# Softplus input gate of the sequence stage: the negated absolute value moves from the Vector engine to the Scalar engine, with new semaphores and a new Vector order

A Trainium2 kernel in raw Bass, reviewed for correctness before it was run.

## The reference

~~~python
import numpy as np
import jax
import jax.numpy as jnp
def _softmax(x, axis=-1):
    return jax.nn.softmax(x, axis=axis)
def _gelu(x):
    return jax.nn.gelu(x, approximate=True)
def _silu(x):
    return jax.nn.silu(x)
def _sigmoid(x):
    return jax.nn.sigmoid(x)
def _layernorm(x, axis=-1, eps=1e-05):
    m = jnp.mean(x, axis=axis, keepdims=True)
    v = jnp.var(x, axis=axis, keepdims=True)
    return (x - m) / jnp.sqrt(v + eps)
def _scatter_add(tgt, idx, src, axis=0):
    return tgt.at[idx].add(src)
def _segment_sum(src, seg, n):
    return jax.ops.segment_sum(src, seg, n)
kernel_name = 'mk_adaln_attn_ffn_d1_seqx_r4_05c4d5'
def setup_inputs(seed: int=0):
    np.random.seed(seed)
    _w = jnp.asarray
    def _rec_inputs():
        import jax
        import jax.numpy as jnp
        _rk = jax.random.key(seed)
        x = -0.0001538 + 1 * jax.random.normal(jax.random.fold_in(_rk, 1), (2, 1024, 256), jnp.float32)
        _lenS = 1024 - jax.random.randint(jax.random.fold_in(_rk, 7), (2,), 0, max(1, 1024 // 4) + 1, jnp.int32)
        _lenS2 = 1024 - jax.random.randint(jax.random.fold_in(_rk, 8), (2,), 0, max(1, 1024 // 4) + 1, jnp.int32)
        cond_1024 = 0.00782532 + 1.00527 * jax.random.normal(jax.random.fold_in(_rk, 11), (2, 256), jnp.float32)
        return (x, cond_1024)
    x, cond_1024 = _rec_inputs()
    def _L0_cond_setup():
        import jax, jax.numpy as jnp
        import numpy as np
        NUM_EXPERTS = 4
        TOP_K = 2
        key = jax.random.key(seed)
        ks = jax.random.split(key, 16)
        B, L, D, E, H = (8, 192, 256, NUM_EXPERTS, 1024)
        s = 0.02
        return {'context_c': jax.random.normal(ks[0], (B, L, D), jnp.float32), 'time_cond': jax.random.normal(ks[1], (B, D), jnp.float32), 'gate_w': jax.random.normal(ks[2], (3 * D, E), jnp.float32) * s, 'gate_b': jnp.zeros((E,), jnp.float32), 'time_w': jax.random.normal(ks[3], (D, 2 * E), jnp.float32) * s, 'time_b': jnp.zeros((2 * E,), jnp.float32), 'ew1': jax.random.normal(ks[4], (E, D, H), jnp.float32) * s, 'eb1': jnp.zeros((E, H), jnp.float32), 'ew2': jax.random.normal(ks[5], (E, H, D), jnp.float32) * s, 'eb2': jnp.zeros((E, D), jnp.float32), 'sw1': jax.random.normal(ks[6], (D, H), jnp.float32) * s, 'sb1': jnp.zeros((H,), jnp.float32), 'sw2': jax.random.normal(ks[7], (H, D), jnp.float32) * s, 'sb2': jnp.zeros((D,), jnp.float32)}
    _L0_cond_all = _L0_cond_setup()
    _L0_cond_in = {k: v for k, v in _L0_cond_all.items() if k in ('gate_w', 'gate_b', 'time_w', 'time_b', 'ew1', 'eb1', 'ew2', 'eb2', 'sw1', 'sb1', 'sw2', 'sb2')}
    del _L0_cond_all
    def _L0_attn_setup():
        import jax, jax.numpy as jnp
        import numpy as np
        H = 16
        RMS_EPS = 1.1920928955078125e-07
        NORM_EPS = 1e-12
        def _rms_norm(t):
            ms = jnp.mean(t * t, axis=-1, keepdims=True)
            return t * jax.lax.rsqrt(ms + RMS_EPS)
        key = jax.random.key(seed)
        k1, k2, k3 = jax.random.split(key, 3)
        B, N, C = (2, 512, 256)
        x = jax.random.normal(k1, (B, N, C), dtype=jnp.float32)
        w_qkv = jax.random.normal(k2, (3 * C, C), dtype=jnp.float32) * C ** (-0.5)
        w_proj = jax.random.normal(k3, (C, C), dtype=jnp.float32) * C ** (-0.5)
        return {'x': x, 'w_qkv': w_qkv, 'w_proj': w_proj}
    _L0_attn_all = _L0_attn_setup()
    _L0_attn_in = {k: v for k, v in _L0_attn_all.items() if k in ('w_qkv', 'w_proj')}
    del _L0_attn_all
    def _L0_cond2_setup():
        import jax, jax.numpy as jnp
        import numpy as np
        key = jax.random.key(seed)
        ks = jax.random.split(key, 8)
        B, L, D, N, K = (4, 1024, 256, 64, 4)
        return {'x': jax.random.normal(ks[0], (B, L, D), dtype=jnp.float32), 'conv_w': jax.random.normal(ks[1], (K, 1, D), dtype=jnp.float32) * 0.1, 'conv_b': jnp.zeros((D,), dtype=jnp.float32), 'Wp': jax.random.normal(ks[2], (D, 2 * N), dtype=jnp.float32) * (1.0 / np.sqrt(D)), 'bp': jnp.zeros((2 * N,), dtype=jnp.float32), 'Ws': jax.random.normal(ks[3], (D, N), dtype=jnp.float32) * (1.0 / np.sqrt(D)), 'bs': jnp.zeros((N,), dtype=jnp.float32), 'A_log': jax.random.normal(ks[4], (N,), dtype=jnp.float32) * 0.02, 'dt_log': jax.random.normal(ks[5], (N,), dtype=jnp.float32) * 0.02, 'Wo': jax.random.normal(ks[6], (N, D), dtype=jnp.float32) * (1.0 / np.sqrt(N)), 'bo': jnp.zeros((D,), dtype=jnp.float32)}
    _L0_cond2_all = _L0_cond2_setup()
    _L0_cond2_in = {k: v for k, v in _L0_cond2_all.items() if k in ('conv_b', 'Wp', 'bp', 'Ws', 'bs', 'A_log', 'dt_log', 'Wo', 'bo')}
    del _L0_cond2_all
    def _L0_ffn_setup():
        import jax, jax.numpy as jnp
        import numpy as np
        B, S, H, FFN, E = (2, 512, 256, 1024, 8)
        key = jax.random.key(seed)
        k0, k1, k2, k3 = jax.random.split(key, 4)
        return {'hidden_states': jax.random.normal(k0, (B, S, H), dtype=jnp.float32), 'Wr': jax.random.normal(k1, (H, E), dtype=jnp.float32) * 0.02, 'br': jnp.zeros((E,), dtype=jnp.float32), 'W1': jax.random.normal(k2, (E, H, FFN), dtype=jnp.float32) * 0.02, 'W2': jax.random.normal(k3, (E, FFN, H), dtype=jnp.float32) * 0.02}
    _L0_ffn_all = _L0_ffn_setup()
    _L0_ffn_in = {k: v for k, v in _L0_ffn_all.items() if k in ('Wr', 'br', 'W1', 'W2')}
    del _L0_ffn_all
    return {'x': x, 'cond_1024': cond_1024, 'L0_cond_gate_w': _L0_cond_in['gate_w'], 'L0_cond_gate_b': _L0_cond_in['gate_b'], 'L0_cond_time_w': _L0_cond_in['time_w'], 'L0_cond_time_b': _L0_cond_in['time_b'], 'L0_cond_ew1': _L0_cond_in['ew1'], 'L0_cond_eb1': _L0_cond_in['eb1'], 'L0_cond_ew2': _L0_cond_in['ew2'], 'L0_cond_eb2': _L0_cond_in['eb2'], 'L0_cond_sw1': _L0_cond_in['sw1'], 'L0_cond_sb1': _L0_cond_in['sb1'], 'L0_cond_sw2': _L0_cond_in['sw2'], 'L0_cond_sb2': _L0_cond_in['sb2'], 'L0_attn_w_qkv': _L0_attn_in['w_qkv'], 'L0_attn_w_proj': _L0_attn_in['w_proj'], 'L0_cond2_conv_b': _L0_cond2_in['conv_b'], 'L0_cond2_Wp': _L0_cond2_in['Wp'], 'L0_cond2_bp': _L0_cond2_in['bp'], 'L0_cond2_Ws': _L0_cond2_in['Ws'], 'L0_cond2_bs': _L0_cond2_in['bs'], 'L0_cond2_A_log': _L0_cond2_in['A_log'], 'L0_cond2_dt_log': _L0_cond2_in['dt_log'], 'L0_cond2_Wo': _L0_cond2_in['Wo'], 'L0_cond2_bo': _L0_cond2_in['bo'], 'L0_ffn_Wr': _L0_ffn_in['Wr'], 'L0_ffn_br': _L0_ffn_in['br'], 'L0_ffn_W1': _L0_ffn_in['W1'], 'L0_ffn_W2': _L0_ffn_in['W2']}
def reference(x, cond_1024, L0_cond_gate_w, L0_cond_gate_b, L0_cond_time_w, L0_cond_time_b, L0_cond_ew1, L0_cond_eb1, L0_cond_ew2, L0_cond_eb2, L0_cond_sw1, L0_cond_sb1, L0_cond_sw2, L0_cond_sb2, L0_attn_w_qkv, L0_attn_w_proj, L0_cond2_conv_b, L0_cond2_Wp, L0_cond2_bp, L0_cond2_Ws, L0_cond2_bs, L0_cond2_A_log, L0_cond2_dt_log, L0_cond2_Wo, L0_cond2_bo, L0_ffn_Wr, L0_ffn_br, L0_ffn_W1, L0_ffn_W2):
    import jax
    import jax.numpy as jnp
    def _L0_cond_ref(context_c, time_cond, gate_w, gate_b, time_w, time_b, ew1, eb1, ew2, eb2, sw1, sb1, sw2, sb2):
        import jax, jax.numpy as jnp
        import numpy as np
        NUM_EXPERTS = 4
        TOP_K = 2
        B, L, D = context_c.shape
        E, K = (NUM_EXPERTS, TOP_K)
        L_head = L_wrist = L // 3
        head = context_c[:, :L_head]
        wrist = context_c[:, L_head:L_head + L_wrist]
        proprio = context_c[:, L_head + L_wrist:]
        full_agg = context_c.mean(axis=1)
        hp_agg = jnp.concatenate([head, proprio], axis=1).mean(axis=1)
        wp_agg = jnp.concatenate([wrist, proprio], axis=1).mean(axis=1)
        gate_in = jnp.concatenate([full_agg, hp_agg, wp_agg], axis=-1)
        gate_logits = gate_in @ gate_w + gate_b
        mod = jax.nn.silu(time_cond) @ time_w + time_b
        scale, shift = jnp.split(mod, 2, axis=-1)
        gate_logits = gate_logits * (1.0 + scale) + shift
        gate_scores = jax.nn.softmax(gate_logits, axis=-1)
        topk_w, topk_i = jax.lax.top_k(gate_scores, K)
        topk_w = topk_w / (topk_w.sum(axis=-1, keepdims=True) + 1e-08)
        onehot = (topk_i[..., None] == jnp.arange(E)[None, None, :]).astype(context_c.dtype)
        w_be = jnp.sum(topk_w[..., None] * onehot, axis=1)
        mask = np.ones((E, L), dtype=np.float32)
        mask[1, L_head:L_head + L_wrist] = 0.0
        mask[2, :L_head] = 0.0
        mask = jnp.asarray(mask)
        out = jnp.zeros_like(context_c)
        for e in range(E):
            h = jax.nn.gelu(context_c @ ew1[e] + eb1[e], approximate=True)
            y = h @ ew2[e] + eb2[e]
            out = out + w_be[:, e][:, None, None] * mask[e][None, :, None] * y
        shared = jax.nn.gelu(context_c @ sw1 + sb1, approximate=True) @ sw2 + sb2
        return out + shared
    def _L0_attn_ref(x, w_qkv, w_proj):
        import jax, jax.numpy as jnp
        import numpy as np
        H = 16
        RMS_EPS = 1.1920928955078125e-07
        NORM_EPS = 1e-12
        def _rms_norm(t):
            ms = jnp.mean(t * t, axis=-1, keepdims=True)
            return t * jax.lax.rsqrt(ms + RMS_EPS)
        B, N, C = x.shape
        D = C // H
        scale = D ** (-0.5)
        qkv = x @ w_qkv.T
        qkv = qkv.reshape(B, N, 3, H, D)
        q = qkv[:, :, 0].transpose(0, 2, 1, 3)
        k = qkv[:, :, 1].transpose(0, 2, 1, 3)
        v = qkv[:, :, 2].transpose(0, 2, 1, 3)
        q = _rms_norm(q)
        k = _rms_norm(k)
        attn = jnp.einsum('bhnd,bhmd->bhnm', q, k) * scale
        attn = jax.nn.softmax(attn, axis=-1)
        y = jnp.einsum('bhnm,bhmd->bhnd', attn, v)
        vnorm = jnp.linalg.norm(v, axis=-1, keepdims=True)
        Vn = v / jnp.maximum(vnorm, NORM_EPS)
        y = y - jnp.sum(y * Vn, axis=-1, keepdims=True) * Vn
        out = y.transpose(0, 2, 1, 3).reshape(B, N, C)
        return out @ w_proj.T
    def _L0_cond2_ref(x, conv_w, conv_b, Wp, bp, Ws, bs, A_log, dt_log, Wo, bo):
        import jax, jax.numpy as jnp
        import numpy as np
        B, L, D = x.shape
        K = conv_w.shape[0]
        N = Ws.shape[1]
        x_pad = jnp.pad(x, ((0, 0), (K - 1, 0), (0, 0)))
        conv = conv_b + sum((x_pad[:, k:k + L, :] * conv_w[k, 0] for k in range(K)))
        proj = conv @ Wp + bp
        B_t = jax.nn.softplus(proj[..., :N])
        C_t = jnp.tanh(proj[..., N:])
        u = x @ Ws + bs
        A = -jax.nn.softplus(A_log)
        dt = jax.nn.softplus(dt_log)
        decay = 1.0 + dt * A
        def step(state, inputs):
            u_t, b_t, c_t = inputs
            state = decay * state + dt * b_t * u_t
            return (state, c_t * state)
        init = jnp.zeros((B, N), dtype=x.dtype)
        xs = tuple((jnp.swapaxes(a, 0, 1) for a in (u, B_t, C_t)))
        _, ys = jax.lax.scan(step, init, xs, unroll=4)
        y = jnp.swapaxes(ys, 0, 1)
        return y @ Wo + bo
    def _L0_ffn_ref(hidden_states, Wr, br, W1, W2):
        import jax, jax.numpy as jnp
        import numpy as np
        B, S, H, FFN, E = (2, 512, 256, 1024, 8)
        b, s, h = hidden_states.shape
        x = hidden_states.reshape(-1, h)
        route = jax.nn.sigmoid(x @ Wr + br)
        max_prob = jnp.max(route, axis=1, keepdims=True)
        max_ind = jnp.argmax(route, axis=1)
        out = jnp.zeros_like(x)
        n_experts = Wr.shape[1]
        for e in range(n_experts):
            mask = (max_ind == e)[:, None].astype(x.dtype)
            y = jax.nn.gelu(x @ W1[e], approximate=False) @ W2[e]
            out = out + mask * y
        out = out * max_prob
        return out.reshape(b, s, h)
    x = x + _L0_attn_ref(_L0_cond_ref(x, cond_1024, L0_cond_gate_w, L0_cond_gate_b, L0_cond_time_w, L0_cond_time_b, L0_cond_ew1, L0_cond_eb1, L0_cond_ew2, L0_cond_eb2, L0_cond_sw1, L0_cond_sb1, L0_cond_sw2, L0_cond_sb2), L0_attn_w_qkv, L0_attn_w_proj)
    x = x + _L0_ffn_ref(_L0_cond2_ref(x, cond_1024[:, None, :], L0_cond2_conv_b, L0_cond2_Wp, L0_cond2_bp, L0_cond2_Ws, L0_cond2_bs, L0_cond2_A_log, L0_cond2_dt_log, L0_cond2_Wo, L0_cond2_bo), L0_ffn_Wr, L0_ffn_br, L0_ffn_W1, L0_ffn_W2)
    return x
_drawn_inputs = setup_inputs
def setup_inputs(seed=0):
    import zlib
    import numpy as np
    out = dict(_drawn_inputs(seed))
    spreads = {'L0_cond_gate_b': (0.0, 2.0),
     'L0_cond_time_b': (0.0, 0.8),
     'L0_cond_eb1': (0.0, 0.552),
     'L0_cond_eb2': (0.0, 0.1),
     'L0_cond_sb1': (0.0, 0.368),
     'L0_cond_sb2': (0.0, 0.1),
     'L0_cond2_conv_b': (0.0, 0.484),
     'L0_cond2_bp': (0.0, 0.495),
     'L0_cond2_bs': (0.0, 0.376),
     'L0_cond2_bo': (0.0, 0.397),
     'L0_ffn_br': (0.0, 0.1)}
    factors = {'L0_cond_gate_w': 64.0,
     'L0_cond2_A_log': 22.126,
     'L0_cond2_dt_log': 8.0,
     'L0_cond_time_w': 6.092}
    for name, (base, spread) in spreads.items():
        noise = np.random.default_rng([zlib.crc32(name.encode()), seed]).standard_normal(out[name].shape)
        drawn = base * np.exp(spread * noise) if base else spread * noise
        out[name] = jnp.asarray(drawn.astype(out[name].dtype))
    for name, factor in factors.items():
        out[name] = (out[name] * factor).astype(out[name].dtype)
    return out
~~~

## The kernel before

This version passed the check below.

Parts that the change does not touch are left out, as marked.

~~~python
from contextlib import ExitStack
import concourse.bass as bass
from concourse import mybir
F32 = mybir.dt.float32
F32R = mybir.dt.float32r
BF16 = mybir.dt.bfloat16
I32 = mybir.dt.int32
ALU = mybir.AluOpType
ACT = mybir.ActivationFunctionType
AX = mybir.AxisListType.X
P = 128
NB, L, C = 2, 1024, 256
CK = C // P
T = NB * L
LT = L // P
TT = T // P
FF = 1024
FC = FF // P
NE, TOPK = 4, 2
STEPS = NB * (1 + TOPK)
QUADS = STEPS * FC // 4
QB = QUADS // NB
H, D = 16, 16
HG = 4
GROUPS = NB * H // HG
VW = 32
N = 64
RE = 8
TILES = (T - RE) // P + RE
TW = TILES + TILES % 2
L3 = L // 3
REGION = [(0, L3), (L3, 2 * L3), (2 * L3, L)]
CUTS = [[(max(a, 512 * t) - 512 * t, min(z, 512 * t + 512) - 512 * t, r)
         for r, (a, z) in enumerate(REGION) if max(a, 512 * t) < min(z, 512 * t + 512)] for t in range(2)]
Q_PART = (0, 0, 1)
K_PART = (0, 1, 0)
TERMS = len(Q_PART)
LANE = 64
STACKED = TERMS * D
LOADS = 2 * TERMS
UNITS = HG * LT
QK_AT = [(1, 15), (1, 23), (2, 15), (2, 23)]
VALUES_AFTER = [2 * v + 6 for v in range(13)] + [31, 33, 35]
FIRST_VALUES_AFTER = [7, 8] + VALUES_AFTER[2:]
TURN_AFTER = [4, 5]
EARLY = 7
RMS_EPS = 1.1920928955078125e-07
NORM_EPS = 1e-12
def layer_kernel(nc, a, out):
    with ExitStack() as ctx:
        def sem(name):
            return ctx.enter_context(nc.semaphore(name))
        base = -(-nc.sbuf_base // 64) * 64
        ARENA = 204 * 1024
        ctx.enter_context(nc.sbuf_tensor("arena", [P, ARENA // 4], F32))
# ... lines 56 to 82 left out
        convb_col = sb("convb_col", [P, CK], F32)
        bp_b = sb("bp_b", [P, 1], F32)
        bp_c = sb("bp_c", [P, 1], F32)
        bs_col = sb("bs_col", [P, 1], F32)
# ... lines 87 to 101 left out
        tri = sb("tri", [P, P], F32)
        ones = sb("ones", [P, P], F32)
        scan_keep = sb("scan_keep", [P, RE, TT], F32)
        iota_e = sb("iota_e", [P, RE], F32)
# ... lines 106 to 125 left out
        token_s = sb("token_s", [P, TILES], I32)
        act_warm = sb("act_warm", [1, 1], F32)
        prob_s = sb("prob_s", [P, TILES], F32)
        tile_i = sb("tile_i", [P, TILES], I32)
# ... lines 130 to 181 left out
        WE = 16384
# ... lines 183 to 193 left out
        at = [split_at + 16384]
        gate_b = sb("gate_b", [P, L], F32, at)
        gate_e = sb("gate_e", [P, L], F32, at)
        gate_c = sb("gate_c", [P, L], F32, at)
        seq_u = sb("seq_u", [P, L], F32, at)
# ... lines 199 to 230 left out
        psum = ctx.enter_context(nc.psum_tensor("psum", [P, 8, 512], F32))
# ... lines 232 to 243 left out
        parts_d = nc.dram_tensor("parts_d", [NB, 4, 2, P, L], F32).ap()
        x3_d = nc.dram_tensor("x3_d", [T, C], F32).ap()
        x2_d = nc.dram_tensor("x2_d", [T, C], F32).ap()
# ... lines 247 to 283 left out
        y_split = sem("y_split")
        qkv_made = sem("qkv_made")
        qkv_out = sem("qkv_out")
        squared = [sem(f"squared{b}") for b in range(NB)]
        summed = sem("summed")
        norm_step = sem("norm_step")
        var_made = sem("var_made")
        rooted = sem("rooted")
        normed = sem("normed")
        turned = sem("turned")
        turned_b = sem("turned_b")
        part_step = sem("part_step")
        part_hi = sem("part_hi")
        part_lo = sem("part_lo")
        parts_out = [sem(f"parts_out{i}") for i in range(2)]
        stack_in = [sem(f"stack_in{i}") for i in range(2)]
        v_ready = sem("v_ready")
        v_base = sem("v_base")
        scored = sem("scored")
        exp_done = sem("exp_done")
        av_done = sem("av_done")
        yT_out = sem("yT_out")
        y_turned = sem("y_turned")
        y_read = sem("y_read")
        post_step = sem("post_step")
        ctx_done = sem("ctx_done")
        ctx_turned = sem("ctx_turned")
        ctxT_out = sem("ctxT_out")
        proj_made = sem("proj_made")
        x2_done = sem("x2_done")
        x2_turned = sem("x2_turned")
        x2T_out = sem("x2T_out")
        conv_done = sem("conv_done")
        seq_made = sem("seq_made")
        seq_step = sem("seq_step")
        second_u = sem("second_u")
        decay_step = sem("decay_step")
        decay_e = sem("decay_e")
        neg_abs = sem("neg_abs")
        soft_log = sem("soft_log")
        soft_exp = sem("soft_exp")
        tanh_done = sem("tanh_done")
        state_out = sem("state_out")
        wo_turned = sem("wo_turned")
        wo_out = sem("wo_out")
        wowr_made = sem("wowr_made")
        wowr_out = sem("wowr_out")
        wowr_base = sem("wowr_base")
        bo_ready = sem("bo_ready")
        bo_spread = sem("bo_spread")
        x3_made = sem("x3_made")
        x3_out = sem("x3_out")
        logits_made = sem("logits_made")
        logits_out = sem("logits_out")
        route_done = sem("route_done")
        onehot_done = sem("onehot_done")
        ranks_made = sem("ranks_made")
        rstep = sem("rstep")
        slots_done = sem("slots_done")
        lanes_made = sem("lanes_made")
        tokens_made = sem("tokens_made")
        probs_hot = sem("probs_hot")
        probs_made = sem("probs_made")
        probs_known = sem("probs_known")
        tokens_known = sem("tokens_known")
        x3_stored = sem("x3_stored")
        expert_in = [sem(f"expert_in{e}") for e in range(RE)]
        xs_in = [sem(f"xs_in{i}") for i in range(2)]
        xs_turned = sem("xs_turned")
        x_hi_out = sem("x_hi_out")
        x_lo_out = sem("x_lo_out")
        w1_hi = sem("w1_hi")
        w1_split = sem("w1_split")
        w1_used = sem("w1_used")
        w2_hi = sem("w2_hi")
        w2_split = sem("w2_split")
        w2_used = sem("w2_used")
# ... lines 361 to 377 left out
        CONSTS = 6
# ... lines 379 to 387 left out
        for b in range(NB):
            late_consts += [(wo_sb[half[b], :], a["Wo"]), (bp_b[half[b], :], one(a["bp"][0:N])),
                            (bp_c[half[b], :], one(a["bp"][N:2 * N])), (bs_col[half[b], :], one(a["bs"])),
                            (decay[half[b], 0:1], one(a["A_log"])), (decay[half[b], 1:2], one(a["dt_log"]))]
        LATE = len(late_consts)
# ... lines 393 to 542 left out
        def _(pool):
            steps = [0]
            def link(ins):
                steps[0] += 1
                ins.then_inc(pool_step, 1)
                pool.wait_ge(pool_step, steps[0])
            pool.memset(ones[:], 1.0).then_inc(ones_made, 1)
            pool.memset(ident[:], 0.0)
            pool.memset(tri[:], 0.0)
# ... lines 552 to 614 left out
            pool.wait_ge(late_in, 16 * LATE)
            pool.tensor_copy(ones_r[:], ones[0:2, :])
            pool.tensor_copy(bo_high[:], bo_row[:]).then_inc(bo_ready, 1)
            pool.wait_ge(bo_ready, 1)
# ... lines 619 to 657 left out
        def _(act):
            act.dma_start(b1_col[:, 0:FC], col(a["sb1"]), allow_slow_non_contiguous=True).then_inc(b1_in, 16)
            for dst, src in ((cond_col[:, 0, :], a["cond"][:, 0:P].rearrange("b p -> p b")),
                             (cond_col[:, 1, :], a["cond"][:, P:C].rearrange("b p -> p b")),
                             (gate_rows[:], a["gate_w"].rearrange("(r p) e -> p r e", p=P)),
                             (time_rows[:], a["time_w"].rearrange("(r p) e -> p r e", p=P)),
                             (gate_bias[:], a["gate_b"].partition_broadcast(NB)),
                             (time_bias[:], a["time_b"].partition_broadcast(NB))):
                act.dma_start(dst, src, allow_slow_non_contiguous=True).then_inc(const_in, 16)
# ... lines 667 to 684 left out
            act.wait_ge(const_in, 16 * CONSTS)
            act.activation(sil[:, 0], cond_col[:], ACT.Exp, scale=-1.0).then_inc(gate_exp, 1)
            def gate_softmax():
                act.wait_ge(gate_logits, 2)
                act.activation(gs[:, 6, 0:NE], gs[:, 5, 0:NE], ACT.Exp).then_inc(gate_exp, 1)
            def setup0(k):
                if 1 <= k <= 4:
# ... lines 692 to 697 left out
            def gelu_quad(q, between=None, turns_from=None, setup=None, units=range(8)):
                for k in units:
# ... lines 700 to 705 left out
                    act.activation(hid[k % 4][:], bank(k % 4), ACT.Gelu_apprx_tanh,
                                   bias=b1_col[:, bass.ds(4 * q + k // 2, 1)]).then_inc(gelu_done, 1)
                    if setup:
                        setup(k)
                    if turns_from is not None and k % 2 == 1:
                        first_part(turns_from + k // 2)
            def exp_unit(g, u):
# ... lines 713 to 717 left out
                act.activation(pexp[mt % 2][:, 2 * j:2 * j + 2, 512 * h:512 * h + 512],
                               psum[:, 2 * r:2 * r + 2, :], ACT.Exp, scale=D ** -0.5)\
                    .then_inc(exp_done, 1)
            def decay_exp():
                act.wait_ge(decay_step, 2)
                act.activation(decay[:, 2:4], decay[:, 2:4], ACT.Exp).then_inc(decay_e, 1)
            def qkv_to_sbuf(b):
                for i in range(LT):
# ... lines 726 to 732 left out
            def y_out(b):
# ... lines 734 to 736 left out
                for n in range(4):
                    t, c = n // 2, n % 2
                    act.wait_ge(unit_done, (b + 1) * 2 * 3 * FC - 1 + t)
                    for x0, x1, r in CUTS[t]:
                        ins = act.activation(y_hi[:, c, 512 * t + x0:512 * t + x1], bank(4 + n)[:, x0:x1],
                                             ACT.Identity, bias=bias_col[:, c, b, r:r + 1])
                    ins.then_inc(y_part, 1)
            act.wait_ge(b1_in, 16)
# ... lines 745 to 774 left out
            qkv_to_sbuf(1)
            for u in range(EARLY, UNITS):
                exp_unit(0, u)
            for g in range(1, GROUPS):
                for u in range(UNITS):
                    exp_unit(g, u)
            act.wait_ge(late_in, 16 * LATE)
            def ctx_to_sbuf(w):
                act.wait_ge(ctx_turned, w + 1)
                after(act, proj_made, w - 1)
                act.copy(ctxT[w % 2][:].rearrange("p i k n -> p (i k n)"), bank(w % 2))\
                    .then_inc(ctxT_out, 1)
            def x2_to_sbuf(w):
                c, s = w % 2, slice(512 * (w // 2), 512 * (w // 2) + 512)
                act.wait_ge(x2_turned, w + 1)
                act.activation(convT[:, c, s], x2_bank(w), ACT.Identity, bias=convb_col[:, c:c + 1],
                               scale=cond_col[:, c, 1:2])
                act.copy(x2T[:, c, s], x2_bank(w)).then_inc(x2T_out, 1)
            ctx_to_sbuf(0)
            ctx_to_sbuf(1)
            act.wait_ge(wo_turned, 1)
            act.copy(woT[:].rearrange("p k n -> p (k n)"), bank(3)[:, 0:C]).then_inc(wo_out, 1)
            ctx_to_sbuf(2)
            ctx_to_sbuf(3)
            act.wait_ge(wowr_made, 1)
            for b in range(NB):
                act.copy(wowr[half[b], b, :], bank(3)[half[b], C:C + RE]).then_inc(wowr_out, 1)
            x2_to_sbuf(0)
            x2_to_sbuf(1)
            ctx_to_sbuf(4)
            ctx_to_sbuf(5)
            x2_to_sbuf(2)
            x2_to_sbuf(3)
            ctx_to_sbuf(6)
            ctx_to_sbuf(7)
            for w in range(4, 8):
                x2_to_sbuf(w)
            first, second = slice(0, 512), slice(512, 1024)
            def half_exp(n, c):
                act.wait_ge(neg_abs, n + 1)
                act.activation(gate_e[:, c], gate_e[:, c], ACT.Exp).then_inc(soft_exp, 1)
            def half_log(n, c):
                act.wait_ge(soft_exp, n + 1)
                act.activation(gate_e[:, c], gate_e[:, c], ACT.Ln, bias=1.0).then_inc(soft_log, 1)
            def output_gate(n, c, made):
                act.wait_ge(seq_made, made)
                act.activation(gate_c[:, c], bank(4 + n), ACT.Tanh, bias=bp_c[:, 0:1]).then_inc(tanh_done, 1)
            half_exp(0, first)
            act.wait_ge(decay_e, 1)
            act.activation(decay[:, 2:4], decay[:, 2:4], ACT.Ln, bias=1.0).then_inc(decay_e, 1)
            half_log(0, first)
            half_exp(1, second)
            output_gate(0, first, 4)
            half_log(1, second)
            act.wait_ge(seq_made, 5)
            act.activation(seq_u[:, second], bank(3), ACT.Identity, bias=bs_col[:, 0:1]).then_inc(second_u, 1)
            output_gate(1, second, 6)
            def x3_to_sbuf(w):
                b, i = w % 2, w // 2 * 2
                act.wait_ge(x3_made, w // 2 + 1)
                act.copy(x3_tm[:, b * LT + i:b * LT + i + 2, :],
                         bank(x3_bank(w)).rearrange("p (i c) -> p i c", i=2)).then_inc(x3_out, 1)
            x3_to_sbuf(0)
            x3_to_sbuf(1)
            act.wait_ge(logits_out, 1)
            act.activation(route[:], route[:], ACT.Sigmoid).then_inc(route_done, 1)
            for w in range(2, TT // 2):
                x3_to_sbuf(w)
                if w % 4 == 3:
                    act.wait_ge(x3_out, w + 1)
                    for h in range(NB):
                        i0 = h * LT + LT // 2 * (w // 4)
                        act.dma_start(x3_rows[w // 4][:, h], x3_tm[:, i0:i0 + LT // 2, :]).then_inc(x3_stored, 16)
            def gelu_tile(s, i):
                act.wait_ge(w1_used, 2 * s + 2)
                after(act, fh_turned, s - 1)
                act.activation(fh[i][:].rearrange("p (h n) -> p h n", h=2),
                               psum[:, 2 * i:2 * i + 2, :], ACT.Gelu).then_inc(fh_out, 1)
            def w1_hi_parts(s, e):
                if isinstance(s, int) and s < RE:
                    act.wait_ge(expert_in[s], 32)
                for h in range(2):
                    if not isinstance(s, int) or s > 2:
                        act.wait_ge(w1_used, 2 * s - 1 + h)
                    elif s == 2:
                        act.wait_ge(w1_used, 1 + h)
                    act.copy(split_quarter(w1b_hi if isinstance(s, int) and s == 1 else w_hi, h), quarter(e, h))\
                        .then_inc(w1_hi, 1)
            def w2_hi_part(s, e, q):
                after(act, w2_used, 2 * s - 1 + q)
# ... lines 865 to 887 left out
            for q in range(2):
                w2_hi_part(0, RE - 1, q)
            act.activation(act_warm[:], ones[0:1, 0:1], ACT.Gelu)
            act.wait_ge(slots_done, 1)
            act.wait_ge(x3_stored, 16 * 2 * NB)
# ... lines 893 to 899 left out
        def _(dve):
            def chain(s):
# ... lines 902 to 906 left out
                return link
            def stt(out, in0, scalar, in1, op0, op1):
                return dve.scalar_tensor_tensor(out=out, in0=in0, scalar=scalar, in1=in1, op0=op0, op1=op1)
            def lo_part(m):
# ... lines 911 to 931 left out
            def region_weights():
                dve.wait_ge(const_in, 16 * CONSTS)
                link(dve.tensor_scalar(region_w[:, 3], by_group[:, 0], 1.0 / L, None, ALU.mult))
                link(stt(region_w[:, 0], by_group[:, 1], 1.0 / (L - L3), region_w[:, 3], ALU.mult, ALU.add))
                link(stt(region_w[:, 1], by_group[:, 2], 1.0 / (L - L3), region_w[:, 3], ALU.mult, ALU.add))
                stt(region_w[:, 2], by_group[:, 2], 1.0 / (L - L3), region_w[:, 0], ALU.mult, ALU.add)\
                    .then_inc(gate_rows_in, 1)
            def gate_offset():
# ... lines 940 to 945 left out
            def gate_shift():
# ... lines 947 to 949 left out
                link(dve.tensor_tensor(gs[:, 0, 0:NE], gs[:, 4, 0:NE], gs[:, 3, 0:NE], ALU.add))
                link(dve.tensor_reduce(gsc[:, 0:1], gs[:, 0, 0:NE], AX, ALU.max))
                dve.tensor_scalar(gs[:, 5, 0:NE], gs[:, 0, 0:NE], gsc[:, 0:1], None, ALU.subtract)\
                    .then_inc(gate_logits, 1)
# ... lines 954 to 958 left out
            def gate_top(k):
                left = gs[:, 7 if k == 0 else 10, 0:NE]
                link(dve.tensor_reduce(gsc[:, 3 + k:4 + k], left, AX, ALU.max))
                link(dve.tensor_scalar(gs[:, 11, 0:NE], left, gsc[:, 3 + k:4 + k], None, ALU.is_equal))
                link(stt(gs[:, 11, 0:NE], gs[:, 11, 0:NE], -8.0, iota_e[0:NB, 0:NE], ALU.mult, ALU.add))
                link(dve.tensor_reduce(gsc[:, 5 + k:6 + k], gs[:, 11, 0:NE], AX, ALU.min))
                link(dve.tensor_scalar(gs[:, 8 + k, 0:NE], gs[:, 11, 0:NE], gsc[:, 5 + k:6 + k], None,
                                       ALU.is_equal))
                if k == 0:
                    link(stt(gs[:, 10, 0:NE], gs[:, 8, 0:NE], -2.0, left, ALU.mult, ALU.add))
            def gate_row():
                link(dve.tensor_scalar(gsc[:, 7:8], gsc[:, 3:4], gsc[:, 4:5], 1e-8, ALU.add, ALU.add))
# ... lines 971 to 973 left out
                link(dve.tensor_scalar(gs[:, 10, 0:NE], gs[:, 8, 0:NE], gs[:, 5, 0:1], None, ALU.mult))
                stt(gs[:, 5, 4:8], gs[:, 9, 0:NE], gs[:, 5, 1:2], gs[:, 10, 0:NE], ALU.mult, ALU.add)\
                    .then_inc(gate_rows_made, 1)
            def gate_known():
# ... lines 978 to 981 left out
            def gate_scales():
                for q in range(2):
                    for r, left_out in ((0, 2.0), (1, 1.0)):
                        stt(by_pass[:, :, 1:3, q, r], picked[:, :, 2:4], left_out, picked[:, :, 0:2],
                            ALU.not_equal, ALU.mult)
                    dve.tensor_copy(by_pass[:, :, 1:3, q, 2], picked[:, :, 0:2])
            def gate_biases():
                dve.wait_ge(bias_in, 16 * 3)
                link(dve.tensor_tensor(eb2w[:], wide(eb2_col[:], 2, NB), wide(picked[:, :, 4:8], 1, CK), ALU.mult))
                of = [eb2w[:, :, :, e] for e in range(NE)]
                bias = [bias_col[:, :, :, r] for r in range(3)]
                link(dve.tensor_tensor(bias[2], of[0], of[3], ALU.add))
                link(dve.tensor_tensor(bias[0], bias[2], of[1], ALU.add))
                link(dve.tensor_tensor(bias[1], bias[2], of[2], ALU.add))
                link(dve.tensor_tensor(bias[2], bias[0], of[2], ALU.add))
                for b in range(NB):
                    ins = dve.tensor_tensor(bias_col[:, :, b, :], bias_col[:, :, b, :], wide(sb2_col[:], 2, 3),
# ... lines 999 to 1028 left out
            def split_quad(q, between=None, turns_from=None, setup=None, units=range(8)):
                for k in units:
# ... lines 1031 to 1041 left out
                    for x0, x1, r in cuts:
                        ins = stt(hl[k % 4][:, x0:x1], hid[k % 4][:, x0:x1], w[r],
                                  hh[k % 4][:, x0:x1].bitcast(F32), ALU.mult, ALU.subtract)
                    ins.then_inc(h_split, 1)
# ... lines 1046 to 1049 left out
            def y_out(b):
                for n in range(4):
# ... lines 1052 to 1054 left out
                    for x0, x1, r in CUTS[t]:
                        ins = stt(y_lo[:, c, 512 * t + x0:512 * t + x1], y[:, x0:x1],
                                  bias_col[:, c, b, r:r + 1],
                                  y_hi[:, c, 512 * t + x0:512 * t + x1].bitcast(F32), ALU.add, ALU.subtract)
# ... lines 1059 to 1066 left out
            dve.wait_ge(decay_step, 1)
            dve.tensor_tensor(decay[:, 2:4], decay[:, 2:4], decay[:, 0:2], ALU.min).then_inc(decay_step, 1)
            nlink = chain(norm_step)
            def sum_squares(b, n):
# ... lines 1071 to 1075 left out
            def mean_squares(b):
# ... lines 1077 to 1079 left out
                if b:
                    inverse_root()
                nlink(dve.tensor_scalar(ssum[:, :, 2 * H:], ssum[:, :, 2 * H:], NORM_EPS ** 2, None, ALU.max))
                dve.reciprocal(v_inv2[:, b * LT:(b + 1) * LT, :], ssum[:, :, 2 * H:])
            def inverse_root():
# ... lines 1085 to 1094 left out
            def norm(b, n):
# ... lines 1096 to 1098 left out
                qk = qk_tm[b][:, 2 * n:2 * n + 2, :].rearrange("p i (h d) -> p i h d", d=D)
                scale = inv_root[0][:, 2 * n:2 * n + 2, :] if b else ssum[:, 2 * n:2 * n + 2, 0:2 * H]
                dve.tensor_tensor(qk, qk, wide(scale, 3, D), ALU.mult)\
                    .then_inc(normed, 1)
            def second_part(w):
# ... lines 1104 to 1173 left out
            for hg in range(1, 3):
                for k in range(2):
                    split_parts(2 * hg - 2 + k)
                take_output(hg)
                finish_group(0, hg)
            with dve.Fori(3, H // HG) as hg:
                take_output(hg)
                finish_group(0, hg)
            with dve.Fori(0, H // HG - 1) as hg:
                take_output(H // HG + hg)
                finish_group(1, hg)
            dve.wait_ge(late_in, 16 * LATE)
            def past_tap(w):
                c, s0 = w % 2, 512 * (w // 2)
                first = 1 if s0 % L == 0 else 0
                dve.wait_ge(x2T_out, w + 1)
                stt(convT[:, c, s0 + first:s0 + 512], x2T[:, c, s0 + first - 1:s0 + 511], cond_col[:, c, 0:1],
                    convT[:, c, s0 + first:s0 + 512], ALU.mult, ALU.add).then_inc(conv_done, 1)
            take_output(GROUPS - 1)
            finish_group(1, H // HG - 1, between=add_x)
            dve.wait_ge(wowr_out, NB)
            dve.tensor_tensor(blr_row[:], bank(3)[:, C + RE:C + 2 * RE], br_row[:], ALU.add).then_inc(wowr_out, 1)
            for w in range(2, 4):
                add_x(w)
            for w in range(2):
                past_tap(w)
            for w in range(4, 6):
                add_x(w)
            for w in range(2, 4):
                past_tap(w)
            for w in range(6, TT // 2):
                add_x(w)
            for w in range(4, 6):
                past_tap(w)
            link = chain(seq_step)
            first, second = slice(0, 512), slice(512, 1024)
            def gate_in(n, c, made):
                dve.wait_ge(seq_made, made)
                link(dve.tensor_scalar(gate_b[:, c], bank(n), bp_b[:, 0:1], None, ALU.add))
                stt(gate_e[:, c], gate_b[:, c], -1.0, gate_b[:, c], ALU.mult, ALU.min).then_inc(neg_abs, 1)
            def states(n, c):
                dve.wait_ge(soft_log, n + 1)
                link(stt(gate_b[:, c], gate_b[:, c], 0.0, gate_e[:, c], ALU.max, ALU.add))
                if n:
                    dve.wait_ge(second_u, 1)
                link(stt(gate_b[:, c], gate_b[:, c], decay[:, 5:6], seq_u[:, c], ALU.mult, ALU.mult))
                link(dve.tensor_tensor_scan(gate_e[:, c], decay[:, 6:7].to_broadcast([P, 512]), gate_b[:, c],
                                            gate_e[:, 511:512] if n else 0.0, ALU.mult, ALU.add))
                dve.wait_ge(tanh_done, n + 1)
                dve.tensor_tensor(seq_u[:, c], gate_e[:, c], gate_c[:, c], ALU.mult).then_inc(state_out, 1)
            gate_in(0, first, 1)
            past_tap(6)
            past_tap(7)
            dve.wait_ge(seq_made, 2)
            link(dve.tensor_scalar(seq_u[:, first], bank(2), bs_col[:, 0:1], None, ALU.add))
            dve.wait_ge(decay_e, 2)
            link(stt(decay[:, 4:6], decay[:, 0:2], 0.0, decay[:, 2:4], ALU.max, ALU.add))
            link(dve.tensor_tensor(decay[:, 6:7], decay[:, 4:5], decay[:, 5:6], ALU.mult))
            link(dve.tensor_scalar(decay[:, 6:7], decay[:, 6:7], -1.0, 1.0, ALU.mult, ALU.add))
            gate_in(1, second, 3)
            states(0, first)
            states(1, second)
            link = chain(rstep)
            dve.wait_ge(logits_made, 1)
            dve.tensor_tensor(route[:], bank(7)[:, 0:TT * RE].rearrange("p (i e) -> p i e", e=RE),
                              wide(blr_row[:], 1, TT), ALU.add).then_inc(logits_out, 1)
            dve.wait_ge(route_done, 1)
            link(dve.tensor_reduce(prob[:], route[:], AX, ALU.max))
            link(dve.tensor_tensor(rt[0][:], route[:], wide(prob[:], 2, RE), ALU.is_equal))
            link(stt(rt[1][:], rt[0][:], -float(RE), wide(iota_e[:], 1, TT), ALU.mult, ALU.add))
            link(dve.tensor_reduce(sl[:], rt[1][:], AX, ALU.min))
            link(stt(onehot_of, wide(iota_e[:], 1, TT), -float(RE), wide(sl[:], 2, RE), ALU.add, ALU.is_equal))
            dve.tensor_tensor_scan(seen[:].rearrange("p e i -> p (e i)"), scan_keep[:].rearrange("p e i -> p (e i)"),
                                   onehot[:].rearrange("p e i -> p (e i)"), 0.0, ALU.mult, ALU.add)\
                .then_inc(onehot_done, 1)
            link(dve.tensor_copy(prob_hi[:], prob[:]))
            link(dve.tensor_tensor(prob_lo[:], prob[:], prob_hi[:].bitcast(F32), ALU.subtract))
            dve.wait_ge(ranks_made, 1)
            link(dve.tensor_tensor(rk[0][:], wide(count_all, 2, TT), wide(iota_tok[:], 1, RE),
                                   ALU.is_gt))
            link(dve.tensor_reduce(re[0][:], rk[0][:], AX, ALU.add))
            link(dve.tensor_scalar(re[1][:], re[0][:], 1.0, None, ALU.max))
            link(dve.tensor_tensor_scan(re[2][:], ones[:, 0:RE], re[1][:], 0.0, ALU.mult, ALU.add))
            link(dve.tensor_tensor(re[3][:], re[2][:], re[1][:], ALU.subtract))
            link(stt(rt[8][:], wide(re[3][:], 1, TT), float(P), rank_all.rearrange("p (e i) -> p i e", e=RE),
                     ALU.mult, ALU.add))
            link(dve.tensor_tensor(rt[0][:], rt[8][:], onehot_of, ALU.mult))
            link(dve.tensor_reduce(sl[:], rt[0][:], AX, ALU.add))
            link(dve.tensor_tensor(past[:], wide(sl[:], 2, TW + 1), wide(iota_start[:], 1, TT), ALU.is_ge))
            dve.tensor_reduce(tile_of[:], past[:, :, 1:TW], AX, ALU.add)
            link(dve.tensor_tensor(in_tile[:], past[:, :, 0:TW], past[:, :, 1:], ALU.subtract))
            link(stt(lane[:], tile_of[:], -float(P), sl[:], ALU.mult, ALU.add))
            dve.tensor_tensor(tile_hot[:, :, 0, :], in_tile[:], wide(token1[:], 2, TW), ALU.mult)
            for n in range(2):
# ... lines 1268 to 1273 left out
            link(dve.tensor_reduce(tf[:], tl[:], AX, ALU.add))
            link(dve.tensor_scalar(tf[:], tf[:], float(RE - 1), None, ALU.min))
            dve.tensor_scalar(tile_i[:], tf[:], -1.0, float(RE - 1), ALU.mult, ALU.add).then_inc(slots_done, 1)
            dve.wait_ge(tokens_made, 1)
# ... lines 1278 to 1313 left out
            def o_tile(s, i, m):
                dve.wait_ge(w2_used, 2 * s + 2)
                dve.wait_ge(x2s_in[i], 16 * m + 16)
                after(dve, out_stored[i], 16 * m)
                stt(fo[i][:], bank(7)[:, 0:C], prob_s[:, bass.ds(s, 1)], x2s[i][:], ALU.mult, ALU.add)\
                    .then_inc(fo_out, 1)
            w1_lo_parts(0, RE - 1)
# ... lines 1321 to 1330 left out
        def _(pe):
            pe.wait_ge(ones_made, 1)
            for n in range(4):
                pe.matmul(bank(7), ones[:], wide(ones[:], 1, 4), start=(n == 0), stop=(n == 3))
            pe.wait_ge(consts_made, 1)
            def fill(m):
# ... lines 1337 to 1394 left out
            for m in range(4):
# ... lines 1396 to 1399 left out
                fill(m)
            def three(o, w, x, first, last):
                for n, (i, j) in enumerate(((0, 0), (0, 1), (1, 0))):
                    ins = pe.matmul(o, w[i], x[j], start=first and n == 0, stop=last and n == 2)
                return ins
            def up(b, v, k):
# ... lines 1406 to 1414 left out
                ins.then_inc(hid_made, 1)
            def down(b, v, k, first, last):
                j, t = k // 2, k % 2
                if t == 0:
                    pe.wait_ge(w_split, (v - k) // 2 + j + 1)
                pe.wait_ge(h_split, v + 1)
                for c in range(CK):
                    s = slice(c * P, (c + 1) * P)
                    ins = three(bank(4 + 2 * t + c), (w2h[j][:, s], w2l[j][:, s]), (hh[k % 4][:], hl[k % 4][:]),
                                first, last)
                ins.then_inc(unit_done, 1)
            def quad(b, q, first=False, last=False, turns_from=None, setup=None):
                for k in range(8):
                    if setup:
                        setup(k)
                    turning = turns_from is not None and k % 2 == 0
                    if turning:
                        turn_qk(turns_from + k // 2, q, k)
                        down(b, 8 * q + k, k, first and k < 2, last and k >= 6)
                        pe.wait_ge(part_lo, turns_from + k // 2 + 1)
                    if b and first and k < 2:
                        pe.wait_ge(qkv_out, LT - 1)
                    if k < 6:
                        up(b, 8 * q + k + 2, k + 2)
                    elif not last:
                        up(b, 8 * (q + 1) + k - 6, k - 6)
                    if b and first and k == 0:
                        pe.wait_ge(qkv_out, LT)
                        pe.wait_ge(y_split, 4)
                    if not turning:
                        down(b, 8 * q + k, k, first and k < 2, last and k >= 6)
            def turn_qk(w, q, k):
                pe.wait_ge(normed, 4)
# ... lines 1448 to 1502 left out
            for b in range(NB):
                q0 = b * QB
                if b == 0:
# ... lines 1506 to 1508 left out
                    up(b, 8 * q0 + 1, 1)
                quad(b, q0, first=True, setup=None if b else setup0)
                quad(b, q0 + 1, setup=None if b else setup1)
                if b:
# ... lines 1513 to 1622 left out
            project(7)
            def keep_warm(n):
                for k in range(n):
                    pe.matmul(bank(6), ident[:], projT[:].rearrange("p k c -> p (k c)"),
                              start=(k == 0), stop=(k == n - 1))
            def sequence(k, n):
                w, src = ((wp_sb[:, :, 0:N], convT), (ws_sb[:], x2T), (wp_sb[:, :, N:2 * N], convT))[k]
                pe.wait_ge(x2T_out, 6 if n == 0 else TT // 2)
                if k != 1:
                    pe.wait_ge(conv_done, 6 if n == 0 else TT // 2)
                if k == 0:
                    pe.wait_ge(ctxT_out, TT // 2)
                elif k == 2:
                    pe.wait_ge(x2_done, TT // 2)
                for c in range(CK):
                    for b in range(NB):
                        s = slice(b * L + 512 * n, b * L + 512 * n + 512)
                        ins = pe.matmul(psum[half[b], 2 * k + n, :], w[:, c, :], src[:, c, s],
                                        start=(c == 0), stop=(c == CK - 1))
                ins.then_inc(seq_made, 1)
            turn_x2(6)
            turn_x2(7)
            for k, n in ((0, 0), (1, 0), (0, 1), (2, 0), (1, 1), (2, 1)):
                sequence(k, n)
            bo_twice = wide(bo_split[:], 1, 2)
            def bias_x3(u):
                for b in range(NB):
                    pe.matmul(bank(x3_bank(2 * u + b)), ones_r[:], bo_twice,
                              start=True, stop=False)
            def make_x3(u):
                for n in range(2):
                    for b in range(NB):
                        i = 2 * u + n
                        ins = pe.matmul(bank(x3_bank(2 * u + b))[:, n * C:(n + 1) * C],
                                        seq_u[half[b], i * P:(i + 1) * P], wo_sb[half[b], :],
                                        start=False, stop=(n == 1))
                ins.then_inc(x3_made, 1)
            pe.wait_ge(bo_ready, 3)
            pe.wait_ge(neg_abs, 2)
            bias_x3(0)
            logits = bank(7)[:, 0:TT * RE].rearrange("p (b i e) -> p i b e", b=NB, e=RE)
            def make_logits(n):
                pe.wait_ge(state_out, n + 1)
                for i in range(4 * n, 4 * n + 4):
                    ins = pe.matmul(logits[:, i], seq_u[:, i * P:(i + 1) * P], wowr[:], start=True, stop=True)
                if n:
                    ins.then_inc(logits_made, 1)
            make_logits(0)
            make_x3(0)
            pe.wait_ge(second_u, 1)
            bias_x3(1)
            pe.wait_ge(tanh_done, 2)
            bias_x3(2)
            make_logits(1)
            make_x3(1)
            def rank():
                pe.wait_ge(onehot_done, 1)
                pe.matmul(count_all, ones[:], seen[:, :, TT - 1], start=True, stop=True)
                pe.matmul(rank_all, tri[:], onehot[:].rearrange("p e i -> p (e i)"), start=True, stop=False)
                pe.matmul(rank_all, ones[:], seen[:].rearrange("p e i -> p (e i)"), start=False, stop=True)\
                    .then_inc(ranks_made, 1)
            rank()
            make_x3(2)
            pe.wait_ge(x3_out, 2)
            bias_x3(3)
            make_x3(3)
            keep_warm(3)
            pe.wait_ge(x3_out, TT // 2)
            for i in range(TT):
                if i % 8 == 0:
                    pe.wait_ge(lanes_made, i // 8 + 1)
                ins = pe.matmul(bank(2)[:, 0:TW], lane_hot[:, i, :], tile_hot[:, i, 0, :],
                                start=(i == 0), stop=(i == TT - 1))
            ins.then_inc(tokens_made, 1)
            pe.wait_ge(probs_hot, 1)
            for i in range(TT):
                ins = pe.matmul(bank(5)[:, 0:2 * TW], lane_hot[:, i, :],
# ... lines 1700 to 1761 left out
_INS = {"x": "x", "cond": "cond_1024", "gate_w": "L0_cond_gate_w", "gate_b": "L0_cond_gate_b",
# ... lines 1763 to 1768 left out
def kernel(**inputs):
# ... lines 1770 to 1775 left out
    for short, name in _INS.items():
        v = _np.ascontiguousarray(inputs[name])
        arrays[f"in_{name}"] = v
        args[short] = nc.dram_tensor(f"in_{name}", v.shape, _mybir.dt.from_np(v.dtype), kind="ExternalInput").ap()
    out = nc.dram_tensor("out_0", (NB, L, C), F32, kind="ExternalOutput").ap()
# ... lines 1781 to 1784 left out
~~~

## The change

The change shortens the path to the input gate's softplus, max(x,0) + ln(1 + exp(-|x|)). The Scalar engine now takes |x + bp| straight from the projection's PSUM bank and applies Exp with scale -1. The Vector engine makes max(x + bp, 0) from the same bank in one instruction and later only adds the two. The first Vector gate step moves behind the last two convolution taps, and a small warm-up Exp loads the activation table before the second half.

~~~diff
--- before.py
+++ after.py
@@ -318,9 +318,10 @@
         seq_step = sem("seq_step")
         second_u = sem("second_u")
         decay_step = sem("decay_step")
         decay_e = sem("decay_e")
-        neg_abs = sem("neg_abs")
+        gate_abs = sem("gate_abs")
+        gate_relu = sem("gate_relu")
         soft_log = sem("soft_log")
         soft_exp = sem("soft_exp")
         tanh_done = sem("tanh_done")
         state_out = sem("state_out")
@@ -809,22 +810,25 @@
             ctx_to_sbuf(7)
             for w in range(4, 8):
                 x2_to_sbuf(w)
             first, second = slice(0, 512), slice(512, 1024)
-            def half_exp(n, c):
-                act.wait_ge(neg_abs, n + 1)
-                act.activation(gate_e[:, c], gate_e[:, c], ACT.Exp).then_inc(soft_exp, 1)
+            def half_exp(n, c, made):
+                act.wait_ge(seq_made, made)
+                act.activation(gate_e[:, c], bank(n), ACT.Abs, bias=bp_b[:, 0:1]).then_inc(gate_abs, 1)
+                act.wait_ge(gate_abs, n + 1)
+                act.activation(gate_e[:, c], gate_e[:, c], ACT.Exp, scale=-1.0).then_inc(soft_exp, 1)
             def half_log(n, c):
                 act.wait_ge(soft_exp, n + 1)
                 act.activation(gate_e[:, c], gate_e[:, c], ACT.Ln, bias=1.0).then_inc(soft_log, 1)
             def output_gate(n, c, made):
                 act.wait_ge(seq_made, made)
                 act.activation(gate_c[:, c], bank(4 + n), ACT.Tanh, bias=bp_c[:, 0:1]).then_inc(tanh_done, 1)
-            half_exp(0, first)
+            half_exp(0, first, 1)
             act.wait_ge(decay_e, 1)
             act.activation(decay[:, 2:4], decay[:, 2:4], ACT.Ln, bias=1.0).then_inc(decay_e, 1)
             half_log(0, first)
-            half_exp(1, second)
+            act.activation(act_warm[:], ones[0:1, 0:1], ACT.Exp)
+            half_exp(1, second, 3)
             output_gate(0, first, 4)
             half_log(1, second)
             act.wait_ge(seq_made, 5)
             act.activation(seq_u[:, second], bank(3), ACT.Identity, bias=bs_col[:, 0:1]).then_inc(second_u, 1)
@@ -1208,23 +1212,23 @@
             link = chain(seq_step)
             first, second = slice(0, 512), slice(512, 1024)
             def gate_in(n, c, made):
                 dve.wait_ge(seq_made, made)
-                link(dve.tensor_scalar(gate_b[:, c], bank(n), bp_b[:, 0:1], None, ALU.add))
-                stt(gate_e[:, c], gate_b[:, c], -1.0, gate_b[:, c], ALU.mult, ALU.min).then_inc(neg_abs, 1)
+                dve.tensor_scalar(gate_b[:, c], bank(n), bp_b[:, 0:1], 0.0, ALU.add, ALU.max).then_inc(gate_relu, 1)
             def states(n, c):
                 dve.wait_ge(soft_log, n + 1)
-                link(stt(gate_b[:, c], gate_b[:, c], 0.0, gate_e[:, c], ALU.max, ALU.add))
+                dve.wait_ge(gate_relu, n + 1)
+                link(dve.tensor_tensor(gate_b[:, c], gate_b[:, c], gate_e[:, c], ALU.add))
                 if n:
                     dve.wait_ge(second_u, 1)
                 link(stt(gate_b[:, c], gate_b[:, c], decay[:, 5:6], seq_u[:, c], ALU.mult, ALU.mult))
                 link(dve.tensor_tensor_scan(gate_e[:, c], decay[:, 6:7].to_broadcast([P, 512]), gate_b[:, c],
                                             gate_e[:, 511:512] if n else 0.0, ALU.mult, ALU.add))
                 dve.wait_ge(tanh_done, n + 1)
                 dve.tensor_tensor(seq_u[:, c], gate_e[:, c], gate_c[:, c], ALU.mult).then_inc(state_out, 1)
-            gate_in(0, first, 1)
             past_tap(6)
             past_tap(7)
+            gate_in(0, first, 1)
             dve.wait_ge(seq_made, 2)
             link(dve.tensor_scalar(seq_u[:, first], bank(2), bs_col[:, 0:1], None, ALU.add))
             dve.wait_ge(decay_e, 2)
             link(stt(decay[:, 4:6], decay[:, 0:2], 0.0, decay[:, 2:4], ALU.max, ALU.add))
@@ -1657,9 +1661,10 @@
                                         seq_u[half[b], i * P:(i + 1) * P], wo_sb[half[b], :],
                                         start=False, stop=(n == 1))
                 ins.then_inc(x3_made, 1)
             pe.wait_ge(bo_ready, 3)
-            pe.wait_ge(neg_abs, 2)
+            pe.wait_ge(gate_abs, 2)
+            pe.wait_ge(gate_relu, 2)
             bias_x3(0)
             logits = bank(7)[:, 0:TT * RE].rearrange("p (b i e) -> p i b e", b=NB, e=RE)
             def make_logits(n):
                 pe.wait_ge(state_out, n + 1)
~~~

## The check

The check is the build for the chip, then a run in the instruction-level simulator with its race detector on. The run must end, and the outputs must be finite and agree with the reference within bounds. The ways it can end:

A. it passes
B. a data race: two accesses to the same memory (SBUF, PSUM or DRAM) that nothing orders, a PSUM bank conflict among them
C. a semaphore race: a wait that different increments can meet, or an increment or clear that is not ordered with a wait and can change what the wait sees
D. deadlock or hang: instructions wait on each other for ever, whether the build finds the cycle, the simulator stops, or the run times out
E. NaN or inf turns up in an output or on the way
F. wrong values: finite, but they differ from the reference by more than the check allows
G. a read of memory that was never written or still holds another tile's data, or an access out of bounds
H. the build refuses the kernel: no space, an operand or instruction that the hardware rules do not allow, or a check of the builder such as low-precision accumulation
I. the chip stops the program with an error

## The review, before the run

**PSUM banks 0 and 1 (least trust).** `sequence(0, n)` writes bank n over both partition halves. Before the change only the Vector engine read these banks, and the Scalar engine worked on the `gate_e` copy after `neg_abs`.

Now the Scalar engine runs `act.activation(gate_e[:, c], bank(n), ACT.Abs, bias=bp_b[:, 0:1])`. The Vector engine runs `dve.tensor_scalar(gate_b[:, c], bank(n), bp_b[:, 0:1], 0.0, ALU.add, ALU.max)`. Both wait only for the same `seq_made` value, 1 for bank 0 and 3 for bank 1. `gate_in` does not wait for `gate_abs`, and `half_exp` does not wait for `gate_relu`.

The Trainium skill's page "PSUM — Partial Sum Buffer" says two engines may not access one bank and quadrant at once, and it includes a Scalar read against a Vector read. Both reads here cover all 128 partitions and 512 columns.

Moving `gate_in(0, first, 1)` behind `past_tap(7)` is program order on one engine, not an edge to the Scalar engine. `past_tap(7)` starts once `x2T_out` is 8. The Scalar engine reaches Abs just after issuing that increment. A 512-column tap and a 512-column activation each take roughly 0.6 µs, so the reads can meet. If `seq_made` is the later event, both engines are released together.

For bank 1 the Vector read follows `decay_e` 2, while Abs follows a Ln and the warm-up Exp. They probably miss each other in time, but nothing enforces it.

Elsewhere each sequence bank has one reading engine: 2 Vector, 3 Scalar, 4 and 5 Scalar. For bank 3 the old code makes the Vector engine wait for `wowr_out` at NB before reading other columns than the Scalar engine reads. That fits a rule of keeping reads apart by bank, and the new code has no such wait. The open point is whether the detector counts two reads as a conflict.

**Bank reuse.** `bias_x3(0)` waits for `gate_abs` 2 and `gate_relu` 2, so all four reads of banks 0 and 1 are complete. The Vector read of bank 2 precedes `gate_in(1)` and is covered as well. Safe.

**Semaphore counts.** `gate_abs` gets two increments from the Scalar engine, with waits at 1, 2 and 2. `gate_relu` gets two from the Vector engine, with waits at 1, 2 and 2. Each has one incrementing engine, in order. Safe.

**Deadlock.** `seq_made` 3 needs `conv_done` 8, which comes from `past_tap(7)`, which needs `x2T_out` 8. The Scalar engine issues that before `half_exp`. `gate_in(0)` needs only `seq_made` 1. There is no cycle.

**gate_e.** The order is Abs, `gate_abs`, Exp, `soft_exp`, Ln, `soft_log`, then the Vector add and scan. Every step is awaited. The Scalar engine is now the first writer of this reused arena space. `seq_made` 1 carries `conv_done` 6, so Vector work through `past_tap(5)` is ordered before it. The aliases themselves are not shown.

**gate_b.** `states` waits for `gate_relu` n + 1 before reading, which replaces the old link. Safe.

**act_warm and ones.** Nothing shown reads the warm-up output. The later Gelu write comes after Scalar waits on Scalar increments issued after the new Exp. `ones` is ordered through the Tensor engine's `ones_made` wait and `seq_made`. Safe.

**bp_b.** The Scalar engine has already waited for `late_in` at 16 * LATE. Safe.

**Numerics and build.** max(x,0) + ln(1 + exp(-|x|)) is exact softplus, and the Exp argument is never positive, so it cannot overflow. Shapes are [128, 512] with [128, 1] scalars. Abs is a filler function in the table set `exp_and_others`. One extra semaphore is unlikely to exhaust the 256 on the core, of which some are reserved. A leftover `neg_abs` in unseen lines is possible but unlikely.

Chances: A 0.35, B 0.56, C 0.01, D 0.02, E 0.01, F 0.01, G 0.01, H 0.02, I 0.01.

Forecast: B

## The result

The version failed with a data race.

~~~text
PsumBankConflict: PSUM bank conflict (core 0): Activation READ(psum) and the earlier DVE READ(psum) both use PSUM bank 0, partitions 0-31, and nothing orders them: the earlier instruction is DVE instruction #623 and engine Activation is only synchronized with DVE instructions through #620. Two engines may not access one 2048-byte PSUM bank within the same 32-partition quadrant at the same time, reads included and whether or not their bytes overlap (here partitions 0-127 on DVE and 0-127 on Activation): the bank is one single-ported RAM per partition and the hardware does not arbitrate. On trn2 the NEFF runs to completion and NRT reports TRAINIUM_NC_ERROR_TYPE_PSUM_COLLISION (NRT_EXEC_COMPLETED_WITH_ERR, code 1004), a colliding read can return corrupted data and a colliding Activation or DVE write is mostly dropped; measured for every pairing of a PE write, an Activation read or write and a DVE read or write in one block, clean across quadrants and across banks. Order the two with a semaphore wait, or put them on different banks. (neuron-cc's scheduler fences such pairs, in a pass concourse does not run; Tile serializes the accesses to each PSUM bank.)
Prior Instruction I-4089 : DVE TensorScalarPtr wait:S[seq_made]>=1 out=[dt.float32@gate_b_183_set:[[1024, 128], [1, 512]]] in=[dt.float32@psum_set:[[4096, 128], [1, 512]], dt.float32@bp_b_64_set:[[1, 128], [1, 1]], 0] op0=AluOpType.add reverse0=False op1=AluOpType.max reverse1=False apply_transpose=False is_tensor_scalar_addr=False is_scalar_tensor_tensor=False is_tensor_tensor_scan=False negate_second_output=False  update:S[gate_relu]++1
Current Instruction I-2313 : ACT Activation wait:S[seq_made]>=1 out=[dt.float32@gate_e_184_set:[[1024, 128], [1, 512]]] in=[dt.float32@psum_set:[[4096, 128], [1, 512]], dt.float32@bp_b_64_set:[[1, 128], [1, 1]], 1, 0] func=ActivationFunctionType.Abs  update:S[gate_abs]++1
~~~

## The repair

A later version passed the same check. Against the failing version:

~~~diff
--- before.py
+++ after.py
@@ -1207,18 +1207,19 @@
                 past_tap(w)
             for w in range(6, TT // 2):
                 add_x(w)
             for w in range(4, 6):
                 past_tap(w)
             link = chain(seq_step)
             first, second = slice(0, 512), slice(512, 1024)
             def gate_in(n, c, made):
                 dve.wait_ge(seq_made, made)
+                dve.wait_ge(gate_abs, n + 1)
                 dve.tensor_scalar(gate_b[:, c], bank(n), bp_b[:, 0:1], 0.0, ALU.add, ALU.max).then_inc(gate_relu, 1)
             def states(n, c):
                 dve.wait_ge(soft_log, n + 1)
                 dve.wait_ge(gate_relu, n + 1)
                 link(dve.tensor_tensor(gate_b[:, c], gate_b[:, c], gate_e[:, c], ALU.add))
                 if n:
                     dve.wait_ge(second_u, 1)
                 link(stt(gate_b[:, c], gate_b[:, c], decay[:, 5:6], seq_u[:, c], ALU.mult, ALU.mult))
                 link(dve.tensor_tensor_scan(gate_e[:, c], decay[:, 6:7].to_broadcast([P, 512]), gate_b[:, c],
~~~

## Why

**The fault.** Two engines now read the same PSUM bank, and nothing orders them. In `half_exp` the Scalar engine runs `act.activation(gate_e[:, c], bank(n), ACT.Abs, bias=bp_b[:, 0:1]).then_inc(gate_abs, 1)`. In `gate_in` the Vector engine runs `dve.tensor_scalar(gate_b[:, c], bank(n), bp_b[:, 0:1], 0.0, ALU.add, ALU.max).then_inc(gate_relu, 1)`. Inside its function each is preceded only by a wait on `seq_made`, at 1 for bank 0 and 3 for bank 1. That orders both reads after the matmuls, but not against each other.

In the version before, only `gate_in` read what `sequence` wrote to banks 0 and 1. The Scalar engine waited for `neg_abs` and worked on `gate_e` in SBUF, so no pair existed.

**How the message arises.** The tool names the Vector `TensorScalarPtr` with `seq_made` >= 1 and an update of `gate_relu`. This is `gate_in(0, first, 1)`, DVE instruction #623. The current instruction is the Scalar `Abs` with the same wait and an update of `gate_abs`, from `half_exp(0, first, 1)`.

The statement that Activation is synchronized only through #620 fits the code. `sequence(0, 0)` waits for `conv_done` 6, which `past_tap(5)` supplies, so `seq_made` 1 carries Vector work up to that tap. After it come `past_tap(6)`, `past_tap(7)` and `gate_in(0, first, 1)`, one Vector instruction each. Counting back from #623 puts `past_tap(5)` at #620. This assumes that the waits take no numbers of their own, which the message suggests by printing the wait on the instruction.

Moving `gate_in(0, first, 1)` behind the two taps gives no edge to the Abs. It is program order on the Vector engine, and the taps' waits for `x2T_out` are met by Scalar instructions that stand before the Abs.

The pair on bank 1 has the same gap. Before `gate_in(1, second, 3)` the Vector engine waits for `decay_e` 2. The Scalar engine issues that increment before the second Abs, so it does not cover that Abs. In the other direction no Scalar wait covers the Vector read. The tool stopped at bank 0, so a report for bank 1 is not run.

**The repair.** The only changed line is `dve.wait_ge(gate_abs, n + 1)` in `gate_in`. The Abs instruction carries the `gate_abs` increment, so the increment marks its completion. `gate_abs` gets one increment per Abs, both from the Scalar engine in order. The value 1 therefore means that the read of bank 0 is over, and 2 that the read of bank 1 is over. The Vector read now follows the Scalar read on both banks. This is a real order between the two accesses, so it cures the fault rather than hiding it.

It closes no cycle. The first Abs needs `seq_made` 1, which needs Vector work only up to `past_tap(5)`. The second needs `seq_made` 3, hence `conv_done` 8 from `past_tap(7)`, which stands before both `gate_in` calls. The repaired version passed.

The Tensor engine's waits for `gate_abs` 2 and `gate_relu` 2 before `bias_x3(0)` stand after both reads and could not order them. With the repair, `gate_relu` 2 already implies `gate_abs` 2. Dropping the first of those waits is not run.

**Not settled.** The message shows missing order. It does not show whether the two reads overlapped in simulated time, or whether the values would have been wrong.

## On a chip

It can do harm: the Trainium skill's page "PSUM — Partial Sum Buffer" reports that on trn2 a Scalar read and a Vector read of one bank and quadrant at once raise `PSUM_COLLISION`, that the run ends with status 1004, and that colliding reads mostly return wrong data. The tool message gives the same error and says that a colliding read can return corrupted data, but whether these two reads would meet in time on a chip is not run.

## The review in hindsight

The review forecast the right letter at 0.56 and named the pair of instructions in the message. The deciding step was "`gate_in` does not wait for `gate_abs`, and `half_exp` does not wait for `gate_relu`." It looked for an edge in each direction instead of treating the moved call as one, and rightly called that move program order on one engine. It also found how far the Scalar engine knows the Vector engine's work: "Vector work through `past_tap(5)` is ordered before it", which matches the message's #620.

One weakness is the remark on bank 1, "They probably miss each other in time". It is an estimate of time and has no bearing on missing order, as the review itself adds with "nothing enforces it". The main reserve was "whether the detector counts two reads as a conflict". The message answers it with "reads included", as the PSUM page already did for the chip. The wait for `wowr_out` on bank 3, which the review cited, pointed the same way.

## What to carry to other kernels

When work moves between engines, list for every PSUM bank which engines now read or write it, and look for a semaphore edge between each pair. Two reads from different engines on one bank and quadrant need that edge even though neither changes the data. A shared wait on the producer releases both readers and orders neither, and moving one of them later in its own engine's program does not by itself add an edge. Carry the edge on the increment of the instruction that reads the bank, and give each bank its own value.
